# A change to a kernel

A Trainium2 kernel in raw Bass. Each change is traced through the code before it is run; then its result is given, and at the end why.

## The inputs

The reference program's inputs, by name, type and shape:

~~~text
x: float32 [4, 512, 256]
fside_16xSxS_0: float32 [16, 512, 512]
cond_64: float32 [4, 64]
mask_BxS_bk0: bool [4, 512]
mask_BxS_bf1: bool [4, 512]
L0_cond_g_in: float32 [256]
L0_cond_null_attn_bias: float32 [16]
L0_cond_Wq: float32 [256, 1024]
L0_cond_Wkv: float32 [256, 128]
L0_cond_Wo: float32 [1024, 256]
L0_cond_g_out: float32 [256]
L0_ffn_weight: float32 [256, 256]
L1_cond_g_norm: float32 [256]
L1_cond_Wq: float32 [256, 1024]
L1_cond_Wkv: float32 [256, 128]
L1_cond_q_scale: float32 [64]
L1_cond_k_scale: float32 [64]
L1_cond_null_attn_bias: float32 [16]
L1_cond_w0: float32 [1, 256]
L1_cond_b0: float32 [256]
L1_cond_g0: float32 [256]
L1_cond_w1: float32 [256, 256]
L1_cond_b1: float32 [256]
L1_cond_g1: float32 [256]
L1_cond_w2: float32 [256, 16]
L1_cond_b2: float32 [16]
L1_cond_Wout: float32 [1024, 256]
L1_cond_g_out: float32 [256]
L1_ffn_w_router: float32 [256, 8]
L1_ffn_w1: float32 [8, 256, 1024]
L1_ffn_w2: float32 [8, 1024, 256]
L1_ffn_bias: float32 [1, 1, 256]
L2_cond_wt: float32 [8, 256]
L2_cond_wg: float32 [8, 64]
L2_cond_w_gate: float32 [8, 256, 128]
L2_cond_w_up: float32 [8, 256, 128]
L2_cond_w_down: float32 [8, 128, 256]
L2_cond_sw_gate: float32 [256, 256]
L2_cond_sw_up: float32 [256, 256]
L2_cond_sw_down: float32 [256, 256]
L2_ffn_Wr: float32 [256, 8]
L2_ffn_W1: float32 [8, 256, 1024]
L2_ffn_W2: float32 [8, 1024, 256]
L3_cond_g_norm: float32 [256]
L3_cond_Wq: float32 [256, 1024]
L3_cond_Wkv: float32 [256, 128]
L3_cond_q_scale: float32 [64]
L3_cond_k_scale: float32 [64]
L3_cond_null_attn_bias: float32 [16]
L3_cond_w0: float32 [1, 256]
L3_cond_b0: float32 [256]
L3_cond_g0: float32 [256]
L3_cond_w1: float32 [256, 256]
L3_cond_b1: float32 [256]
L3_cond_g1: float32 [256]
L3_cond_w2: float32 [256, 16]
L3_cond_b2: float32 [16]
L3_cond_Wout: float32 [1024, 256]
L3_cond_g_out: float32 [256]
L3_ffn_gate_w: float32 [8, 256]
L3_ffn_w1: float32 [8, 256, 512]
L3_ffn_w2: float32 [8, 512, 256]
L3_ffn_w3: float32 [8, 256, 512]
~~~

## The kernel

This version passes the check below. Parts that the changes do not touch are left out, as marked.

~~~python
from contextlib import ExitStack, contextmanager
import concourse.bass as bass
from concourse import mybir
F32 = mybir.dt.float32
BF16 = mybir.dt.bfloat16
I32 = mybir.dt.int32
U8 = mybir.dt.uint8
ALU = mybir.AluOpType
ACT = mybir.ActivationFunctionType
AX = mybir.AxisListType
ds = bass.ds
P = 128
B, S, D = 4, 512, 256
# ... lines 14 to 17 left out
H, DH = 16, 64
# ... lines 19 to 23 left out
class Memory:
# ... lines 25 to 40 left out
    def sem(self, name):
        self.semaphores.append(self.nc.alloc_semaphore(name=f"{self.prefix}_{name}"))
        return self.semaphores[-1]
# ... lines 44 to 69 left out
def make_constants(nc, c, x):
    with ExitStack() as stack:
        m = Memory(nc, stack, "const")
        filled = m.sem("filled")
        done = m.sem("done")
# ... lines 75 to 91 left out
def relative_bias(nc, c, layers):
    with ExitStack() as stack:
# ... lines 94 to 106 left out
        loaded = [m.sem(f"loaded{j}") for j in J]
        rev_stored = [m.sem(f"rev_stored{j}") for j in J]
        names = "dist_made link mv_ready rooting rstd_ready pre_ready act_ready t_ready t_copied h_ready o_ready row_ready".split()
        (dist_made, link_s, mv_ready, rooting, rstd_ready, pre_ready, act_ready, t_ready, t_copied, h_ready, o_ready, row_ready) = (m.sem(x) for x in names)
# ... lines 111 to 218 left out
NULLS = 2 * DH + H
def attention_inputs(nc, c, l, w, cond, mask, stack, block):
# ... lines 221 to 224 left out
    wq = m.sb("wq", [P, KD, H * DH])
# ... lines 226 to 228 left out
    null_k, nsq, nn = m.sb("null_k", [P, DH]), m.sb("nsq", [P, DH]), m.sb("nn", [P, 1])
    qs, ks = m.sb("qs", [P, DH]), m.sb("ks", [P, DH])
    stats, mv = m.sb("stats", [P, B, QT, 6]), m.sb("mv", [P, B, QT, 2])
    xn = c.h
    kf, ksq, kn = m.sb("kf", [P, B, QT, DH]), m.sb("ksq", [P, QT, DH]), m.sb("kn", [P, B, QT])
    kdup = [m.sb(f"kdup{n}", [P, QT, 2, DH]) for n in range(2)]
    sq = [m.sb(f"sq{n}", [P, H, DH]) for n in range(2)]
    q_sb = [m.sb(f"q_sb{n}", [P, H, DH]) for n in range(4)] if cosine else None
# ... lines 237 to 241 left out
    (loaded, cleared, link_s, xn_ready, xt_ready, xt_copied, kv_ready, kv_read, kdup_ready, kt_ready, kt_copied, wn_ready) = (m.sem(s) for s in names)
    names = "mv_ready rooting rstd_ready null_summed null_floored null_root k_summed k_floored k_root q_summed q_floored q_root".split()
    (mv_ready, rooting, rstd_ready, null_summed, null_floored, null_root, k_summed, k_floored, k_root, q_summed, q_floored, q_root) = (m.sem(s) for s in names)
    names = "q_ready q_copied q_squared q_kept qt_ready qt_copied_a qt_copied_v nsn_scaled nsn_ready".split()
    (q_ready, q_copied, q_squared, q_kept, qt_ready, qt_copied_a, qt_copied_v, nsn_scaled, nsn_ready) = (m.sem(s) for s in names)
# ... lines 247 to 249 left out
    def _(sp):
# ... lines 251 to 255 left out
        sp.dma_start(wkv[:, :, 0:2 * DH], w["Wkv"].rearrange("(k p) n -> p k n", p=P)).then_inc(loaded, 16)
        sp.dma_start(wq[:], w["Wq"].rearrange("(k p) n -> p k n", p=P)).then_inc(loaded, 16)
        for n in range(2):
            sp.dma_start(mask_w[DH * n:DH * n + 1, :], mask.rearrange("b s -> (b s)").rearrange("(a n) -> a n", a=1)).then_inc(loaded, 16)
# ... lines 260 to 292 left out
    def _(dve):
# ... lines 294 to 298 left out
        def null_and_mask():
# ... lines 300 to 307 left out
            for n in range(2):
                at = slice(DH * n, DH * n + 1)
# ... lines 310 to 314 left out
            flat = wq[:].rearrange("p k (h d) -> p (k h) d", d=DH)
            pair = null_k[:].unsqueeze(1).to_broadcast([P, H, DH])
            for k in range(KD):
                link(nc.vector.scalar_tensor_tensor(out=sq[k][:], in0=flat[:, H * k:H * (k + 1), :], scalar=-1.0 if cosine else -DH ** -0.5, in1=pair,
                                                    op0=ALU.mult, op1=ALU.mult))
                nc.vector.tensor_reduce(wkv[:, k, 2 * DH:], sq[k][:], AX.X, ALU.add).then_inc(wn_ready, 1)
# ... lines 321 to 339 left out
        def keys(b):
            dve.wait_ge(kv_read, 3 * (b + 1))
            if cosine:
                dve.wait_ge(k_root, b + 1)
                link(nc.vector.tensor_tensor(kf[:, b, :, :], kf[:, b, :, :], kn[:, b, :].unsqueeze(2).to_broadcast([P, QT, DH]), ALU.mult))
            if b >= 2:
                dve.wait_ge(kt_ready, b - 1)
            for n in range(2):
                if cosine:
                    nc.vector.tensor_tensor(kdup[b % 2][:, :, n, :], kf[:, b, :, :], ks[:].unsqueeze(1).to_broadcast([P, QT, DH]), ALU.mult).then_inc(kdup_ready, 1)
                else:
                    nc.vector.tensor_scalar(kdup[b % 2][:, :, n, :], kf[:, b, :, :], DH ** -0.5, None, ALU.mult).then_inc(kdup_ready, 1)
# ... lines 352 to 354 left out
        def keep_q(t):
            dve.wait_ge(q_copied, t + 1)
            dve.wait_ge(q_root, t + 1)
            nc.vector.tensor_tensor(q_sb[t % 4][:], q_sb[t % 4][:], qn[:, t, :].unsqueeze(2).to_broadcast([P, H, DH]), ALU.mult).then_inc(q_kept, 1)
# ... lines 359 to 395 left out
    def _(a):
        def take_xt(b):
            a.wait_ge(xt_ready, b + 1)
            for k in range(KD):
                nc.scalar.activation(c.xt[:, k, S * b:S * (b + 1)], x_ps[:, k, :], ACT.Copy, scale=g[:, k:k + 1]).then_inc(xt_copied, 1)
        def take_kv(b):
            a.wait_ge(kv_ready, b + 1)
            kv = x_ps[:].rearrange("p k s -> p (k s)").rearrange("p (k s) -> p k s", k=KD)[:, :, 0:2 * NULLS].rearrange("p k (t n) -> p k t n", n=NULLS)
            nc.scalar.activation(kf[:, b, :, :].rearrange("p (k t) d -> p k t d", k=KD), kv[:, :, :, 0:DH], ACT.Copy).then_inc(kv_read, 1)
            nc.scalar.activation(c.v[:, QT * b:QT * (b + 1), :].rearrange("p (k t) d -> p k t d", k=KD), kv[:, :, :, DH:2 * DH], ACT.Copy).then_inc(kv_read, 1)
            nc.scalar.activation(c.nsn[:, b, :, :].rearrange("p (k t) d -> p k t d", k=KD), kv[:, :, :, 2 * DH:], ACT.Copy).then_inc(kv_read, 1)
        def take_kt(b):
            a.wait_ge(kt_ready, b + 1)
            nc.scalar.activation(c.kt[:, b, :], x_ps[:, 0, :], ACT.Copy).then_inc(kt_copied, 1)
        def take_q(t):
# ... lines 411 to 414 left out
            nc.scalar.activation(q_sb[t % 4][:].rearrange("p h d -> p (h d)"), flat, ACT.Copy).then_inc(q_copied, 1)
# ... lines 416 to 420 left out
        def turned_q(t):
            a.wait_ge(qt_ready, t + 1)
            nc.scalar.activation(c.qt[:, :, P * t:P * (t + 1)], qt_ps[:], ACT.Copy).then_inc(qt_copied_a, 1)
        def take_qt(n):
            b, i = wide_q[n]
            a.wait_ge(q_ready, n + 1)
            nc.scalar.activation(c.qt[:, i, S * b:S * (b + 1)], q_ps[n // 2 % 2][:, n % 2, :], ACT.Copy).then_inc(qt_copied_a, 1)
# ... lines 428 to 482 left out
                last = nc.tensor.transpose(x_ps[:, 0, t * P:(t + 1) * P], kdup[b % 2][:, t, :, :].rearrange("p n d -> p (n d)"), c.ident[:])
            last.then_inc(kt_ready, 1)
        def project_q(t):
            if t >= 2:
                pe.wait_ge(q_copied, t - 1)
                pe.wait_ge(q_squared, t - 1)
            for n in range(2):
                for k in range(KD):
                    last = nc.tensor.matmul(q_ps[t % 2][:, n, :], c.xt[:, k, P * t:P * (t + 1)], wq[:, k, S * n:S * (n + 1)], start=(k == 0), stop=(k == KD - 1))
            last.then_inc(q_ready, 1)
        def turn_q(t):
            pe.wait_ge(q_kept, t + 1)
            if t:
                pe.wait_ge(qt_copied_a, t)
            for i in range(HP):
                last = nc.tensor.transpose(qt_ps[:, i, :], q_sb[t % 4][:, 2 * i:2 * i + 2, :].rearrange("p h d -> p (h d)"), c.ident[:])
            last.then_inc(qt_ready, 1)
        def project_qt(n):
            b, i = wide_q[n]
            if n >= 4:
                pe.wait_ge(qt_copied_v if n % 2 else qt_copied_a, n // 2 - 1)
            for k in range(KD):
                last = nc.tensor.matmul(q_ps[n // 2 % 2][:, n % 2, :], wq[:, k, P * i:P * (i + 1)], c.xt[:, k, S * b:S * (b + 1)], start=(k == 0), stop=(k == KD - 1))
            last.then_inc(q_ready, 1)
        pe.wait_ge(loaded, 16 * n_loads)
        turn_x(0)
        for b in range(B):
            pe.wait_ge(xt_copied, KD * (b + 1))
            if cosine:
                for j in range(QT):
                    t = QT * b + j
                    project_q(t)
                    if j == 0:
                        project_kv(b)
                    if j == 2 and b + 1 < B:
                        turn_x(b + 1)
                    if j == 3:
                        turn_k(b)
                    if t >= 2:
                        turn_q(t - 2)
            else:
                for i in range(HP):
                    project_qt(HP * b + i)
                    if i == 1:
                        project_kv(b)
                    if i == 4 and b + 1 < B:
                        turn_x(b + 1)
                    if i == 7:
                        turn_k(b)
        if cosine:
            for t in (NT - 2, NT - 1):
                turn_q(t)
def rounds(engine, n, one):
    one(0, True, False)
    with engine.Fori(1, n - 1) as i:
        one(i, False, False)
    one(n - 1, False, True)
def counted(engine, value):
    return value if isinstance(value, int) else engine.to_reg(value)
def attention(nc, c, l, bias_of, causal_select):
    cosine = l != 0
    ORDER = (0, 3, 1, 2)
    NG = HP * QT
    NP = NG * B
    ROUND = QT * B
    LAG = 3
    with ExitStack() as stack:
        m = Memory(nc, stack, f"att{l}")
        if cosine:
            bias = [[m.sb(f"bias{n}{hh}", [P, S]) for hh in range(2)] for n in range(2)]
        else:
            bias = [[[m.sb(f"bias{n}{hh}{q}", [P, P * (q + 1)]) for q in range(QT)] for hh in range(2)] for n in range(2)]
        sc = [c.h[:, QT * n:QT * (n + 1), :].rearrange("p t d -> p (t d)").rearrange("p (h s) -> p h s", h=2) for n in range(4)]
        pr = [m.sb(f"pr{n}", [P, 2, S]) for n in range(3)]
        pt = [m.sb(f"pt{n}", [P, 2 * S]) for n in range(4)]
        nmax, rsum, rinv = (m.sb(x, [P, B, QT, H]) for x in ("nmax", "rsum", "rinv"))
        rexp = m.sb("rexp", [P, B, 2, DH])
        rb_sb = m.sb("rb_sb", [P, B, P])
        s_ps = [[m.ps(f"s_ps{n}{hh}", [P, S]) for hh in range(2)] for n in range(2)]
        pt_ps = m.ps("pt_ps", [P, 2, 2 * QT, DH])
# ... lines 563 to 585 stand in the diff
                sp.wait_ge(c.bands_stored, 32)
            for i in range(HP):
                if i >= 2:
                    sp.wait_ge(s_read, 2 * ROUND * (i - 1))
                if cosine:
                    for hh in range(2):
                        sp.dma_start(bias[i % 2][hh][:], bias_of(i, hh)).then_inc(bias_loaded[i % 2][0], 16)
                else:
                    for q in ORDER:
                        for hh in range(2):
                            sp.dma_start(bias[i % 2][hh][q][:], bias_of(i, hh, q)).then_inc(bias_loaded[i % 2][q], 16)
        @block.gpsimd
        def _(pool):
            def select(i, q):
                if causal_select:
                    pool.wait_ge(bias_loaded[i % 2][q], 32 * (i // 2 + 1))
                    for hh in range(2):
                        diag = bias[i % 2][hh][q][:, P * q:P * (q + 1)]
                        pool.affine_select(out=diag, in_=diag, compare_op=ALU.is_ge, fill=NEG, base=0,
                                           pattern=[[-1, P]], channel_multiplier=1).then_inc(bias_ready, 1)
            for q in ORDER[0:2]:
                select(0, q)
            for G in range(NG):
                if G + 2 < NG:
                    i, q, _ = steps[B * (G + 2)]
                    select(i, q)
                pool.wait_ge(s_read, 2 * B * (G + 1))
                pool.tensor_tensor(group_ap(c.p_null, G), group_ap(nmax, G), group_ap(c.nsn, G), ALU.subtract).then_inc(null_less, 1)
                pool.wait_ge(null_ready, G + 1)
                pool.wait_ge(p_ready, 2 * B * (G + 1))
                pool.tensor_tensor(group_ap(rsum, G), group_ap(rsum, G), group_ap(c.p_null, G), ALU.add).then_inc(sum_ready, 1)
                pool.wait_ge(rinv_ready, G + 1)
                if G:
                    pool.wait_ge(rb_ready, G)
                pool.tensor_copy(rexp[:], group_ap(rinv, G).unsqueeze(3).to_broadcast([P, B, 2, DH])).then_inc(rexp_ready, 1)
                pool.tensor_tensor(group_ap(c.p_null, G), group_ap(c.p_null, G), group_ap(rinv, G), ALU.mult).then_inc(null_out, 1)
            pool.wait_ge(null_out, NG)
        @block.vector
        def _(dve):
            def largest(p):
                i, q, b = steps[p]
                n = P * (q + 1)
                if p % B == 0:
                    if causal_select:
                        dve.wait_ge(bias_ready, 2 * (p // B + 1))
                    elif p % ROUND == 0:
                        dve.wait_ge(bias_loaded[i % 2][0], 32 * (i // 2 + 1))
                for hh in range(2):
                    h = 2 * i + hh
                    dve.wait_ge(s_ready, 2 * p + hh + 1)
                    if p >= 4:
                        dve.wait_ge(p_ready, 2 * (p - 4) + hh + 1)
# ... lines 638 to 647 stand in the diff
            def put_out(G):
                i, q, _ = steps[B * G]
                dve.wait_ge(rb_copied, G + 1)
                dve.wait_ge(pv_done, B * (G + 1))
                nc.vector.tensor_tensor(c.out_t[:, i, :].rearrange("p (b q s) -> p b q s", b=B, q=QT)[:, :, q, :],
                                        o_ps[:], rb_sb[:], ALU.mult).then_inc(out_ready, 1)
            largest(0)
# ... lines 655 to 661 stand in the diff
                if p % B == 2 and p > B:
                    put_out(p // B - 1)
            dve.wait_ge(out_ready, NG)
        @block.scalar
        def _(a):
            def exponentials(p):
                i, q, b = steps[p]
                n = P * (q + 1)
                for hh in range(2):
# ... lines 671 to 687 stand in the diff
                    a.wait_ge(out_ready, G)
                nc.scalar.activation(rb_sb[:], rb_ps[:], ACT.Copy).then_inc(rb_copied, 1)
            for p in range(NP + 4):
                if p < NP:
# ... lines 692 to 698 stand in the diff
        @block.tensor
        def _(pe):
            def scores(p):
                i, q, b = steps[p]
                n = P * (q + 1)
                tok = slice(S * b + P * q, S * b + P * (q + 1))
                for hh in range(2):
                    d = slice(DH * hh, DH * (hh + 1))
                    if p >= 2:
                        pe.wait_ge(s_read, 2 * (p - 2) + hh + 1)
                    nc.tensor.matmul(s_ps[p % 2][hh][:, 0:n], c.ones_b[d, :], c.kmask[d, b, 0:n], start=True, stop=False)
                for hh in range(2):
                    d = slice(DH * hh, DH * (hh + 1))
                    nc.tensor.matmul(s_ps[p % 2][hh][:, 0:n], c.qt[d, i, tok], c.kt[d, b, 0:n], start=False, stop=True).then_inc(s_ready, 1)
# ... lines 713 to 719 stand in the diff
                        for n in range(2):
# ... lines 721 to 727 stand in the diff
                    pe.wait_ge(rb_copied, G)
                for b in range(B):
                    last = nc.tensor.transpose(rb_ps[:, b, :], rexp[:, b, :, :].rearrange("p n d -> p (n d)"), c.ident[:])
# ... lines 731 to 737 stand in the diff
                    for hh in range(2):
                        last = nc.tensor.matmul(o_ps[DH * hh:DH * (hh + 1), b, :], c.v[:, QT * b + kb, :],
                                                pt[p % 4][:, P * ((q + 1) * hh + kb):P * ((q + 1) * hh + kb + 1)], start=(kb == 0), stop=(kb == q))
                last.then_inc(pv_done, 1)
            scores(0)
            scores(1)
            for p in range(NP + 4):
                if p + 2 < NP:
                    scores(p + 2)
                if p < NP:
                    turn(p)
                if p % B == 1 and p > B:
                    turn_sums(p // B - 1)
                if LAG <= p < NP + LAG:
                    values(p - LAG)
def attention_output(nc, c, l, w_out, g_out, cond, later, stack, block):
    m = Memory(nc, stack, f"out{l}")
    wo = m.sb("wo", [P, HP, D])
    g = m.sb("g", [P, D])
    null_v = m.sb("null_v", [P, 1])
    null_cols = m.sb("null_cols", [P, HP, H])
    null_w = m.sb("null_w", [H, D])
    pn_t = m.sb("pn_t", [H, 2, S])
    yn = m.sb("yn", [P, 2, QT, D])
    stats, mv = m.sb("stats", [P, QT, 6]), m.sb("mv", [P, QT, 2])
    y_ps = [m.ps(f"y_ps{n}", [P, QT, D]) for n in range(2)]
    two_banks = m.ps("two_banks", [P, KD, S])
    pn_ps, nw_ps = two_banks[:, 0, :], two_banks[:, 1, 0:D]
    loaded, cleared, cols_ready, nw_ready, nw_copied = (m.sem(x) for x in ("loaded", "cleared", "cols_ready", "nw_ready", "nw_copied"))
    pn_ready, pn_copied, y_ready, yn_ready, h_ready, link_s = (m.sem(x) for x in ("pn_ready", "pn_copied", "y_ready", "yn_ready", "h_ready", "link"))
    mv_ready, rooting, rstd_ready = m.sem("mv_ready"), m.sem("rooting"), m.sem("rstd_ready")
    @block.sync
    def _(sp):
        sp.dma_start(wo[:], w_out.rearrange("(c p) n -> p c n", p=P)).then_inc(loaded, 16)
        sp.dma_start(g[:], row(g_out)).then_inc(loaded, 16)
        for n in range(2):
            sp.dma_start(null_v[DH * n:DH * (n + 1), :], cond[1:2, :].rearrange("a d -> d a")).then_inc(loaded, 16)
        for dst, src, semaphore in later:
            sp.dma_start(dst, src).then_inc(semaphore, 16)
    @block.gpsimd
    def _(pool):
        pool.memset(null_cols[:], 0.0).then_inc(cleared, 1)
        pool.wait_ge(loaded, 64)
        for b in range(B):
            pool.wait_ge(mv_ready, QT * (b + 1))
            inverse_root(pool, c, mv[:, :, 1], ALU.add, EPS, rooting, b + 1, rstd_ready)
            pool.wait_ge(yn_ready, QT * (b + 1))
            pool.tensor_tensor(c.h[:, QT * b:QT * (b + 1), :], yn[:, b % 2, :, :], g[:].unsqueeze(1).to_broadcast([P, QT, D]),
                               ALU.mult).then_inc(h_ready, 1)
        pool.wait_ge(h_ready, B)
    @block.scalar
    def _(a):
        a.wait_ge(nw_ready, 1)
        nc.scalar.activation(null_w[:], nw_ps[0:H, :], ACT.Copy).then_inc(nw_copied, 1)
        for b in range(B):
            a.wait_ge(pn_ready, b + 1)
            if b >= 2:
                a.wait_ge(y_ready, b - 1)
            nc.scalar.activation(pn_t[:, b % 2, :], pn_ps[0:H, :], ACT.Copy).then_inc(pn_copied, 1)
    @block.vector
    def _(dve):
        linked = [0]
        def link(ins):
            linked[0] += 1
            ins.then_inc(link_s, 1)
            dve.wait_ge(link_s, linked[0])
        dve.wait_ge(loaded, 64)
        dve.wait_ge(cleared, 1)
        flat = null_cols[:].rearrange("p c h -> p (c h)")
        for n in range(2):
            rows = slice(DH * n, DH * (n + 1))
            nc.vector.tensor_copy(flat[rows, n:n + (H + 2) * (HP - 1) + 1:H + 2], null_v[rows, :].to_broadcast([DH, HP])).then_inc(cols_ready, 1)
        for b in range(B):
            dve.wait_ge(y_ready, b + 1)
            for t in range(QT):
                nc.vector.bn_stats(stats[:, t, :], y_ps[b % 2][:, t, :]).then_inc(link_s, 1)
            linked[0] += QT
            dve.wait_ge(link_s, linked[0])
            for t in range(QT):
                nc.vector.bn_aggr(mv[:, t, :], stats[:, t, :]).then_inc(mv_ready, 1)
# ... lines 818 to 848 left out
class TernaryLinear:
    def __init__(self, nc, c, weight, stack):
# ... lines 851 to 856 left out
        names = "loaded part_ready sum_ready w_ready wt_ready wt_copied ht_ready ht_copied y_ready x_ready link".split()
        (self.loaded, self.part_ready, self.sum_ready, self.w_ready, self.wt_ready, self.wt_copied, self.ht_ready, self.ht_copied,
         self.y_ready, self.x_ready, self.link_s) = (m.sem(x) for x in names)
    def prepare(self, block):
# ... lines 861 to 866 left out
        def _(dve):
# ... lines 868 to 874 left out
            dve.wait_ge(self.sum_ready, 1)
# ... lines 876 to 881 left out
        def _(pe):
            pe.wait_ge(self.part_ready, 1)
            nc.tensor.matmul(self.s_ps[:], c.ones_f[:], part[:], start=True, stop=True).then_inc(self.sum_ready, 1)
    def apply(self, block, h_ready, h_ps, y_ps, y_read):
# ... lines 886 to 894 left out
        def _(a):
            a.wait_ge(self.wt_ready, 1)
            for k in range(KD):
                nc.scalar.activation(w_t[:, k, :], h_ps[:, k, 0:D], ACT.Copy).then_inc(self.wt_copied, 1)
            for b in range(B):
# ... lines 900 to 902 left out
                for k in range(KD):
                    nc.scalar.activation(h_t[:, b % 2, k, :], h_ps[:, k, :], ACT.Copy).then_inc(self.ht_copied, 1)
# ... lines 905 to 932 left out
def shared(nc, stack):
# ... lines 934 to 936 left out
    c.before, c.ones_b = m.sb("before", [P, P], BF16), m.sb("ones_b", [P, P], BF16)
# ... lines 938 to 940 left out
    c.x_loaded, c.bands_stored, c.rows_cleared = m.sem("x_loaded"), m.sem("bands_stored"), m.sem("rows_cleared")
    return c
def attention_memory(nc, stack, c, l):
    m = Memory(nc, stack, f"mem{l}")
    c.kt = m.sb("kt", [P, B, S])
    c.v = m.sb("v", [P, NT, DH])
# ... lines 947 to 960 left out
def route(nc, c, mx, src, w_router, sorted_rows, r, ahead, stack, block, after=None, beside=None, cond=None, w_cond=None):
# ... lines 962 to 964 left out
    g_t, wg_t = m.sb("g_t", [DH, B]), m.sb("wg_t", [DH, E])
# ... lines 966 to 983 left out
    (loaded, iota_ready, iota_f, wt_ready, wr_ready, xt_ready, xt_copied, logits_ready, lg_ready, exp_ready, sel_ready, rank_ready,
     pos_ready, link_s) = (m.sem(x) for x in names)
# ... lines 986 to 1016 left out
    def _(a):
        if mx.by_rows:
            a.wait_ge(wt_ready, 1)
            nc.scalar.activation(wr[:], w_ps, ACT.Copy).then_inc(wr_ready, 1)
        for b in range(B):
            for k in range(KD):
                a.wait_ge(xt_ready, KD * b + k + 1)
                nc.scalar.activation(c.xt[:, k, S * b:S * (b + 1)], x_ps[k][:], ACT.Copy).then_inc(xt_copied, 1)
# ... lines 1025 to 1029 left out
    def _(pe):
# ... lines 1031 to 1035 left out
        for b in range(B + 1):
# ... lines 1037 to 1045 left out
            if b >= 1:
# ... lines 1047 to 1051 left out
                for t in range(QT * (b - 1), QT * b):
# ... lines 1053 to 1055 left out
                    if cond is not None:
                        last = nc.tensor.matmul(l_ps[:, t, :], g_t[:, b - 1:b].to_broadcast([DH, P]), wg_t[:], start=False, stop=True)
# ... lines 1058 to 1140 left out
class CapacityWeights:
    def __init__(self, nc, stack, mx, w1, w2):
# ... lines 1143 to 1145 left out
        self.w1_loaded, self.w2_loaded = ([m.sem(f"{x}_loaded{n}") for n in range(2)] for x in ("w1", "w2"))
# ... lines 1147 to 1150 left out
def experts_by_capacity(nc, c, mx, cw, sorted_rows, expert_rows, r, func, bias=None):
# ... lines 1152 to 1154 left out
    with ExitStack() as stack:
# ... lines 1156 to 1163 left out
        xs_loaded = [m.sem(f"xs_loaded{n}") for n in range(2)]
        bias_sb = m.sb("bias", [P, D]) if bias is not None else None
        names = "xt_ready xt_copied h_ready hid_ready y_ready y_copied bias_loaded prepared".split()
        (xt_ready, xt_copied, h_ready, hid_ready, y_ready, y_copied, bias_loaded, prepared) = (m.sem(x) for x in names)
# ... lines 1168 to 1280 left out
class TileWeights:
    def __init__(self, nc, stack, mx, weights):
# ... lines 1283 to 1287 left out
        self.loaded = m.sem("loaded")
        self.loads = [(t[:], w.rearrange("e (k p) f -> p (e k) f", p=P), self.loaded)
                      for t, w in zip((self.wa, self.wb, self.wd), weights)]
def experts_by_tile(nc, c, mx, tw, sorted_rows, expert_rows, r):
# ... lines 1292 to 1295 left out
    with ExitStack() as stack:
# ... lines 1297 to 1309 left out
        xs_loaded = [m.sem(f"xs_loaded{n}") for n in range(G)]
# ... lines 1311 to 1313 left out
        (xt_ready, xt_copied, ab_ready, act_ready, lin_ready, hid_ready, ht_ready, ht_copied, y_ready, y_copied) = (m.sem(x) for x in names)
# ... lines 1315 to 1318 left out
        def _(sp):
# ... lines 1320 to 1323 left out
            with sp.Fori(0, R - 1) as i:
                for n in range(G):
                    turned = sp.to_reg(i * G + n + 1)
                    sp.wait_ge(xt_ready, 1)
                    sp.wait_ge(xt_ready, turned)
# ... lines 1329 to 1382 left out
        def _(a):
            def one(i, first, last):
                for n in range(G + (2 if last else 0)):
                    if n < G:
# ... lines 1387 to 1391 left out
                        nc.scalar.activation(act[n % 2][:], a_ps[n % 2][:, 0:F], ACT.Copy if mx.gate else ACT.Silu).then_inc(act_ready, 1)
                    if n < G + 1 and not (first and n < 1):
# ... lines 1394 to 1397 left out
                        nc.scalar.activation(hid_t[v % 2][:], t_ps[:], ACT.Copy).then_inc(ht_copied, 1)
                    if not (first and n < 2):
# ... lines 1400 to 1403 left out
                        nc.scalar.activation(ys[v % G][:], y_ps[v % 2][:], ACT.Copy).then_inc(y_copied, 1)
# ... lines 1405 to 1429 left out
def combine(nc, c, mx, expert_rows, r, start, dst, stack, block, rows=None):
# ... lines 1431 to 1433 left out
    cleared, added = m.sem("cleared"), m.sem("added")
# ... lines 1435 to 1458 left out
class SharedExpert:
    def __init__(self, nc, c, w_gate, w_up, w_down, stack):
# ... lines 1461 to 1469 left out
        (self.loaded, self.gu_ready, self.act_ready, self.lin_ready, self.hid_ready, self.ht_ready, self.ht_copied, self.y_ready,
         self.h_ready) = (m.sem(x) for x in names)
# ... lines 1472 to 1501 left out
    def scalar(self, a):
        nc = self.nc
        for t in range(NT + 2):
            if t < NT:
# ... lines 1506 to 1508 left out
                nc.scalar.activation(self.act[t % 2][:], self.gu_ps[t % 2][:, 0, :], ACT.Copy).then_inc(self.act_ready, 1)
            if 1 <= t <= NT:
# ... lines 1511 to 1513 left out
                nc.scalar.activation(self.hid_t[(t - 1) % 2][:], self.t_ps[:], ACT.Copy).then_inc(self.ht_copied, 1)
# ... lines 1515 to 1538 left out
def clear_rows(nc, c, rows):
    with ExitStack() as stack:
        m = Memory(nc, stack, "clr")
        zeroed = m.sem("zeroed")
# ... lines 1543 to 1557 left out
def build(nc, d, out):
# ... lines 1559 to 1569 left out
    with ExitStack() as stack:
# ... lines 1571 to 1631 left out
        with ExitStack() as inner:
# ... lines 1633 to 1637 left out
            with stage(nc) as (stack, block):
                added, per_tile = combine(nc, c, f3, done, r, c.x, c.x, stack, block)
                out_stored = Memory(nc, stack, "end").sem("out_stored")
# ... lines 1641 to 1663 left out
~~~

## The check

Each version is built for the chip and then run in the instruction-level simulator with its race detector on. The run must end, and the outputs must be finite and agree with the reference within bounds. A version can fail by a data race, a semaphore race, a deadlock, NaN or inf, wrong values, a read of memory that it has not written, or a refusal by the build. The simulator fills memory that was never written with NaN and refuses most reads of bytes that still belong to an earlier tile. The race detector takes semaphore waits and drains, with what follows from them, as order. Queue order serves between TensorE's matmuls and transposes, except in the row-tile case below; on another engine it does not order a compute instruction's write after an earlier compute instruction's read, whatever the distance. It also counts as data races, when nothing orders them, two engines on one PSUM bank and 32-partition quadrant, reads included; two matmuls from different row tiles of one tiling mode into one bank and quadrant; and two Pool instructions in which different Q7 cores both read or both write the same 16 partitions, the cores being counted from each operand's start partition. A wait on an engine's compute instruction covers its earlier compute instructions. Most reads of SBUF or PSUM bytes last written under another tensor's name are refused, padding included.

## Change 1, to the kernel above

~~~diff
--- before.py
+++ after.py
@@ -563,23 +563,21 @@
         o_ps = m.ps("o_ps", [P, B, P])
         rb_ps = m.ps("rb_ps", [P, B, P])
         bias_loaded = [[m.sem(f"bias_loaded{n}{q}") for q in range(1 if cosine else QT)] for n in range(2)]
-        names = ("bias_ready s_ready s_read p_ready pt_ready pt_copied pv_done null_less null_ready sum_ready rinv_ready rexp_ready "
+        names = ("bias_ready s_ready s_read p_ready pv_done null_less null_ready sum_ready rinv_ready rexp_ready "
                  "rb_ready rb_copied out_ready null_out").split()
-        (bias_ready, s_ready, s_read, p_ready, pt_ready, pt_copied, pv_done, null_less, null_ready, sum_ready, rinv_ready, rexp_ready,
+        (bias_ready, s_ready, s_read, p_ready, pv_done, null_less, null_ready, sum_ready, rinv_ready, rexp_ready,
          rb_ready, rb_copied, out_ready, null_out) = (m.sem(x) for x in names)
         block = stack.enter_context(nc.Block())
+        pt_ready, pt_copied = ([m.sem(f"{x}{n}") for n in range(2)] for x in ("pt_ready", "pt_copied"))
         steps = [(i, q, b) for i in range(HP) for q in ORDER for b in range(B)]
         def bias_ap(i, q, hh):
             return bias[i % 2][hh][:, P * (QT - 1 - q):S] if cosine else bias[i % 2][hh][q][:]
-        def turned(p):
+        def turned(p, n):
             blocks = 2 * (steps[p][1] + 1)
-            return (pt[p % 4][:, 0:P * blocks].rearrange("p (c n s) -> p c n s", n=2, s=DH),
-                    pt_ps[:, :, 0:blocks, :].rearrange("p n c s -> p c n s"))
+            return pt[p % 4][:, 0:P * blocks].rearrange("p (c n s) -> p c n s", n=2, s=DH)[:, :, n, :], pt_ps[:, n, 0:blocks, :]
         def group_ap(tile, G):
             i, q, _ = steps[B * G]
             return tile[:, :, q, 2 * i:2 * i + 2]
-        def taken_by_vector(p):
-            return steps[p][1] == 0 or p % 2 == 1
         @block.sync
         def _(sp):
             if cosine:
@@ -638,10 +636,10 @@
                     nc.vector.tensor_tensor_reduce(sc[p % 4][:, hh, 0:n], s_ps[p % 2][hh][:, 0:n], bias_ap(i, q, hh), -1.0, c.nsn[:, b, q, h:h + 1],
                                                    ALU.add, ALU.min, nmax[:, b, q, h:h + 1]).then_inc(s_read, 1)
             def take_pt(p):
-                dve.wait_ge(pt_ready, 2 * (p + 1))
+                dve.wait_ge(pt_ready[1], p + 1)
                 if p >= 4:
                     dve.wait_ge(pv_done, p - 3)
-                nc.vector.tensor_copy(*turned(p)).then_inc(pt_copied, 1)
+                nc.vector.tensor_copy(*turned(p, 1)).then_inc(pt_copied[1], 1)
             def invert(G):
                 dve.wait_ge(sum_ready, G + 1)
                 nc.vector.reciprocal(group_ap(rinv, G), group_ap(rsum, G)).then_inc(rinv_ready, 1)
@@ -655,7 +653,7 @@
             for p in range(NP + 4):
                 if p + 1 < NP:
                     largest(p + 1)
-                if 1 <= p <= NP and taken_by_vector(p - 1):
+                if 1 <= p <= NP:
                     take_pt(p - 1)
                 if p % B == 0 and p:
                     invert(p // B - 1)
@@ -671,17 +669,18 @@
                     h = 2 * i + hh
                     a.wait_ge(s_read, 2 * p + hh + 1)
                     if p >= 3 and hh == 0:
-                        a.wait_ge(pt_ready, 2 * (p - 2))
+                        for n in range(2):
+                            a.wait_ge(pt_ready[n], p - 2)
                     nc.scalar.activation(pr[p % 3][:, hh, 0:n], sc[p % 4][:, hh, 0:n], ACT.Exp, scale=-1.0, bias=nmax[:, b, q, h:h + 1],
                                          accum_out=rsum[:, b, q, h:h + 1]).then_inc(p_ready, 1)
             def null_keys(G):
                 a.wait_ge(null_less, G + 1)
                 nc.scalar.activation(group_ap(c.p_null, G), group_ap(c.p_null, G), ACT.Exp).then_inc(null_ready, 1)
             def take_pt(p):
-                a.wait_ge(pt_ready, 2 * (p + 1))
+                a.wait_ge(pt_ready[0], p + 1)
                 if p >= 4:
                     a.wait_ge(pv_done, p - 3)
-                nc.scalar.activation(*turned(p), ACT.Copy).then_inc(pt_copied, 1)
+                nc.scalar.activation(*turned(p, 0), ACT.Copy).then_inc(pt_copied[0], 1)
             def take_rb(G):
                 a.wait_ge(rb_ready, G + 1)
                 if G:
@@ -692,7 +691,7 @@
                     exponentials(p)
                 if p < NP and p % B == B - 1:
                     null_keys(p // B)
-                if 1 <= p <= NP and not taken_by_vector(p - 1):
+                if 1 <= p <= NP:
                     take_pt(p - 1)
                 if p % B == 2 and p > B:
                     take_rb(p // B - 1)
@@ -713,7 +712,8 @@
             def turn(p):
                 q = steps[p][1]
                 if p:
-                    pe.wait_ge(pt_copied, p)
+                    for n in range(2):
+                        pe.wait_ge(pt_copied[n], p)
                 for hh in range(2):
                     pe.wait_ge(p_ready, 2 * p + hh + 1)
                     for kb in range(q + 1):
@@ -721,7 +721,7 @@
                             d = slice(DH * n, DH * (n + 1))
                             last = nc.tensor.transpose(pt_ps[:, n, (q + 1) * hh + kb, :], pr[p % 3][d, hh, P * kb:P * (kb + 1)], c.ident[d, d])
                             if hh == 1 and kb == q:
-                                last.then_inc(pt_ready, 1)
+                                last.then_inc(pt_ready[n], 1)
             def turn_sums(G):
                 pe.wait_ge(rexp_ready, G + 1)
                 if G:
@@ -731,7 +731,8 @@
                 last.then_inc(rb_ready, 1)
             def values(p):
                 _, q, b = steps[p]
-                pe.wait_ge(pt_copied, p + 1)
+                for n in range(2):
+                    pe.wait_ge(pt_copied[n], p + 1)
                 if b == 0 and p:
                     pe.wait_ge(out_ready, p // B)
                 for kb in range(q + 1):
~~~

### Trace

**Step 1. The diff, hunk by hunk.**
- Hunk 1: `pt_ready` and `pt_copied` become lists of two semaphores each, allocated after `nc.Block()` is entered. `turned(p, n)` returns one half `n` of `pt[p % 4]` and `pt_ps[:, n, 0:blocks, :]`. `taken_by_vector` is removed.
- Hunk 2: VectorE `take_pt` waits on `pt_ready[1] >= p + 1`, copies half 1 and increments `pt_copied[1]`.
- Hunk 3: VectorE runs `take_pt(p - 1)` on every trip with `1 <= p <= NP`.
- Hunk 4: `exponentials` waits on both `pt_ready[n] >= p - 2`. ScalarE `take_pt` waits on `pt_ready[0]`, copies half 0 and increments `pt_copied[0]`.
- Hunk 5: ScalarE runs `take_pt(p - 1)` on every trip with `1 <= p <= NP`.
- Hunk 6: `turn(p)` waits on both `pt_copied[n] >= p`.
- Hunk 7: the last transpose of each half increments `pt_ready[n]`.
- Hunk 8: `values(p)` waits on both `pt_copied[n] >= p + 1`.

**Step 2. Sizes and banks.** `S = 512` and `P = 128` give QT = 4, and HP = 8, so NP = 8·4·4 = 128. `pt_ps` is `[P, 2, 8, 64]`. The transposed `pr` and `c.ident` carry no dtype argument, while `ones_b` names BF16 explicitly, which points to fp32; the default itself lies in lines left out.

In fp32 a half is 8·64·4 = 2048 bytes, one bank. The PSUM count is `s_ps` 4 banks, `pt_ps` 2, `o_ps` 4·128·4 = 2048 bytes, `rb_ps` 2048 bytes: 8 banks in all. The eight fit only if each tensor starts on a bank boundary, so half 0 is one bank X and half 1 is the next bank Y.

**Step 3. Do ScalarE and VectorE now meet in one bank?** The Trainium skill, "PSUM — Partial Sum Buffer", states that two engines on one bank and quadrant collide even when both only read. ScalarE reads `pt_ps[:, 0, 0:blocks, :]`, bank X. VectorE reads `pt_ps[:, 1, 0:blocks, :]`, bank Y. With `blocks` at most 8, neither read crosses its 2048 bytes. The two reads share no bank.

**Step 4. Does a reader meet TensorE's writes?** Each transpose writes `pt_ps[:, n, (q + 1) * hh + kb, :]`, with `n` innermost. For p = 0 (q = 0) the order is (hh0, n0), (hh0, n1), (hh1, n0) with `pt_ready[0]` to 1, then (hh1, n1) with `pt_ready[1]` to 1.

ScalarE may start reading bank X while the last n = 1 transpose still writes bank Y. That is a different bank. All writes into X come from `d = 0:64`, one row tile, and end with the instruction that increments `pt_ready[0]`. All writes into Y come from `d = 64:128` and end with the one that increments `pt_ready[1]`. Each reader waits for its own bank's last writer, and that wait covers earlier TensorE instructions. Neither engine touches the other bank.

**Step 5. Overwriting `pt_ps`.** `turn(p)` waits on `pt_copied[0] >= p` and `pt_copied[1] >= p`. Each engine runs `take_pt(0..127)` once in order and adds 1 each time. `turn(1)` needs 1 and 1, meaning both halves of step 0 are read. `turn(64)` needs 64 and 64, and `turn(127)` needs 127 and 127. Both banks are drained before the next transposes arrive.

**Step 6. The destination `pt[p % 4]`.** The view `p (c n s)` puts half n of block c at columns 128c + 64n to 128c + 64n + 63. For q = 3, c runs 0 to 7, so ScalarE writes 0–63, 128–191 and onward, and VectorE writes 64–127, 192–255 and onward. The bytes are disjoint and together cover 0 to 1023, the same mapping as the old single copy (`p n c s -> p c n s`). Both operands have shape `[128, blocks, 64]`.

`values(p)` reads columns `P * ((q + 1) * hh + kb)` upward, at most 128·blocks, after both `pt_copied[n] >= p + 1`. Every byte read is therefore written first. For reuse, slot p % 4 was last read by `values(p - 4)`. Both engines keep `wait_ge(pv_done, p - 3)`: p = 4 needs 1, and p = 127 needs 124, where `values(123)` supplies the 124th increment.

The old write-after-write between engines on a slot is ordered through the same chain: copy, `pt_copied`, `values`, `pv_done`, copy.

**Step 7. Reuse of `pr`.** `exponentials(p)` overwrites `pr[p % 3]`, last read by `turn(p - 3)`. After that turn each `pt_ready[n]` equals p − 2. At p = 3 both waits ask for 1, and at p = 127 both ask for 125. Partitions 0–63 are read by the n = 0 transposes and 64–127 by n = 1, and both are waited for before hh = 0. The hh = 1 activation follows those waits on the same queue.

**Step 8. Can the new waits form a cycle?** The trip orders are:
- TensorE trip p: `scores(p+2)`, `turn(p)`, `turn_sums`, `values(p-3)`.
- ScalarE trip p: `exponentials(p)`, `null_keys`, `take_pt(p-1)`, `take_rb`.
- VectorE trip p: `largest(p+1)`, `take_pt(p-1)`, `invert`, `put_out`.

`turn(p)` needs `take_pt(p-1)` from trip p of both engines. Ahead of it on VectorE stands `largest(p+1)`, which needs `scores(p+1)` (TensorE trip p−1) and `exponentials(p-3)`. Ahead of it on ScalarE stands `exponentials(p)`, which needs `largest(p)` (VectorE trip p−1) and `turn(p-3)`. `take_pt(p-1)` itself needs `turn(p-1)` and `values(p-5)`, from TensorE trips p−1 and p−2. `scores(p+2)` needs `largest(p)` from VectorE trip p−1.

The sums chain for G = 0 runs as follows. `null_keys(0)` is at ScalarE trip 3, before `take_pt(2)`. It needs `null_less`, which Pool gives after `largest(3)` (VectorE trip 2). `invert(0)` is at VectorE trip 4, after `take_pt(3)`, which needs `turn(3)`. That turn needs ScalarE's `take_pt(2)`, which is reachable. `turn_sums(0)` comes at TensorE trip 5, after `turn(5)`, whose copies of step 4 sit in trip 5 and need nothing later.

`take_rb(0)` at ScalarE trip 6 follows `take_pt(5)`. `put_out(0)` at VectorE trip 6 needs `take_rb(0)` and `values(3)` (TensorE trip 6). That follows `turn(6)`, which needs `take_pt(5)`, standing before `put_out` and `take_rb` in their trips. `values(4)` at TensorE trip 7 needs `out_ready >= 1`, and `turn(7)` before it needs VectorE trip 7, reached once `put_out(0)` is done. Every dependency points backward.

**Step 9. The tail.** `take_pt(127)` runs at trip 128 and needs `pt_ready[n] = 128` from `turn(127)`. `values(127)` at trip 130 needs `pt_copied[n] = 128`, the exact totals.

**Step 10. Semaphores and operands.** Each new semaphore has a single incrementing engine and rises by one per step, so every wait value is met by one definite increment. The names `pt_ready0`, `pt_ready1`, `pt_copied0`, `pt_copied1` are distinct, and the count grows by two per call. `sem` calls `nc.alloc_semaphore` and appends to `self.semaphores`. How `Memory` clears and frees them lies in lines left out, and the printed `sem` does not depend on the block. ScalarE and VectorE may both read PSUM and write SBUF with a strided 3-D pattern. The removed `taken_by_vector` held no waits.

**Step 11. Weighing.** No race, cycle or unwritten read follows from the printed lines. The riskiest new access is the concurrent read of `pt_ps` by two engines, ScalarE's possibly while TensorE finishes half 1. It is closed by `pt_ps[:, n, 0:blocks, :]` keeping each engine in its own 2048-byte bank, together with `last.then_inc(pt_ready[n], 1)`. The remaining doubt is the unseen handling of semaphores allocated after the block is entered. The version is expected to pass.

Verdict before the run: it passes the check (chance of passing: 88 in 100).

### Result

The version produced NaN or inf.

~~~text
NonfiniteError: att0_pt_ps has 27648 nan elements, 42.1875%
~~~

## Trying a fix

The message counts 27648 NaN among 65536 elements of `pt_ps`; 128·8·64 = 65536 is one half at q = 3, first read for p = 4. Every transpose had run, so the NaN came through `pr`. In `exponentials`, `n = P * (q + 1)` is the width. The change's `for n in range(2):` rebinds it, leaving `n` at 1. From p = 3 both activations therefore write only column `0:1`, and `rsum` sums one column. At p = 4, `pr[1]` holds columns 0 to 127 from p = 1; 128 to 511 were never written. That bounds the NaN at 6 blocks of 8, or 49152; the smaller count likely reflects bytes left by earlier tensors. The width must survive the waits: renaming the loop variable suffices. The other new loops reuse no width afterwards.

~~~diff
--- before.py
+++ after.py
@@ -670,6 +670,6 @@
                     a.wait_ge(s_read, 2 * p + hh + 1)
                     if p >= 3 and hh == 0:
-                        for n in range(2):
-                            a.wait_ge(pt_ready[n], p - 2)
+                        for half in range(2):
+                            a.wait_ge(pt_ready[half], p - 2)
                     nc.scalar.activation(pr[p % 3][:, hh, 0:n], sc[p % 4][:, hh, 0:n], ACT.Exp, scale=-1.0, bias=nmax[:, b, q, h:h + 1],
                                          accum_out=rsum[:, b, q, h:h + 1]).then_inc(p_ready, 1)
~~~

With `half` as the loop variable, `n` stays `P * (q + 1)` in both activations, so every column of `pr` that `turn` transposes is written and `rsum` covers the whole row. The waits keep their semaphores and values, so no count, order or space changes. What remains is a second fault hidden by the early stop: a race between the split copies or semaphore handling in left-out lines. The separate banks and paired waits speak against it. Chance of passing: 91 in 100.

The patched version passed the check.

The run confirms that the kernel passes once the loop variable no longer rebinds `n`; the patched version was not run on a chip. It does not explain 27648: "likely reflects bytes left by earlier tensors" is a guess at left-out lines. "Never written" holds for writes under `pr`'s name. The patch cures the fault, adds no order and gives up nothing.

## Why change 1 failed

The rule comes from the code's language: a Python `for` does not open a scope of its own, so it rebinds a name of the enclosing function, and later uses of the name see the new value. Before the change nothing between the assignment of the width and the activation rebound it, so the same activation line was safe.

A chip would be harmed too (not run), since probabilities and row sums are wrong on any schedule.

The trace in hindsight. Step 7 visited the faulty lines but checked only the waits and the readers they cover: "At p = 3 both waits ask for 1, and at p = 127 both ask for 125." Those numbers hold, but the step took the activation's slices as unchanged. Evaluating `0:n` on the first trip that enters the loop would have shown the fault. Step 1 recorded hunk 4's change to `exponentials` as waits only and did not list `n` as a touched name.

Step 11's "No race, cycle or unwritten read follows from the printed lines" is false: `turn(4)` reads columns that `pr` had not been given. Step 6's coverage of `pt` is right, but its source data was never traced back to `pr`. The deciding bank and reuse steps, 3 to 5, hold on recount, and the patched version keeps their lines.

To carry over. When a change adds a `for` loop inside a kernel-building function, check whether its variable is already bound there, and evaluate every later use of the name on the first trip that enters the loop.
